# A change to a kernel

A Trainium2 kernel in raw Bass. Each change is traced through the code before it is run; then its result is given, and at the end why.

## The inputs

From the reference program:

~~~python
kernel_name = 'mk_gnn_resnorm_d2_gnn_r16_cf1a6d'
~~~

The reference program's inputs, by name, type and shape:

~~~text
x: float32 [6250, 128]
src: int32 [200000]
dst: int32 [200000]
edge_type_8: int32 [200000]
node_type_4: int32 [6250]
L0_gnn_W: float32 [128, 256]
L0_gnn_b: float32 [128]
L1_gnn_W_Q: float32 [4, 128, 128]
L1_gnn_W_K: float32 [4, 128, 128]
L1_gnn_W_V: float32 [4, 128, 128]
L1_gnn_W_edge: float32 [8, 128, 128]
L1_gnn_mu: float32 [8]
~~~

## The kernel

This version passes the check below. Parts that the changes do not touch are left out, as marked.

~~~python
from collections import namedtuple
from contextlib import ExitStack
import concourse.bass as bass
from concourse import mybir
ALU = mybir.AluOpType
ACT = mybir.ActivationFunctionType
AX = mybir.AxisListType.X
F32 = mybir.dt.float32
BF16 = mybir.dt.bfloat16
I32 = mybir.dt.int32
U32 = mybir.dt.uint32
P = 128
RUN = 8
COLS = 2 * RUN
BLOCK = COLS * P
WIN = 64
EDGE = WIN // 2
NW = 8
GCOLS = 16
# ... lines 20 to 29 left out
def gnn_kernel(nc, x, src, dst, etype, ntype, w0, b0, wq, wk, wv, we, mu, out):
    N, D = x.shape
    E = src.shape[0]
    NT = wq.shape[0]
    ET = we.shape[0]
    assert D == P and NT * D == 512 and ET * D == 1024
    TILES = -(-N // P)
    LAST = N - (TILES - 1) * P
    NPAD = TILES * P
    NBLK = -(-E // BLOCK)
# ... lines 40 to 43 left out
    NCOLS = -(-E // P)
    CBLKS = -(-NCOLS // P)
    CFULL = E // P
    CTAIL = E - CFULL * P
    NAT = CBLKS * P
    NGR = NAT // GCOLS
    KEYS = TILES * NW
# ... lines 51 to 56 stand in the diff
    COPY = 50
# ... lines 58 to 63 left out
    with ExitStack() as ctx:
        def sb(name, shape, dt=F32):
            return ctx.enter_context(nc.sbuf_tensor(name, shape, dt))
        def sem(name):
            return ctx.enter_context(nc.semaphore(name))
        table = nc.dram_tensor("kv_table", (NPAD * ET, 2 * D), F32, kind="Internal").ap()
        table_rows = table.rearrange("(n e) c -> n (e c)", e=ET)
# ... lines 71 to 76 stand in the diff
        picks = sb("picks", [P, TILES * P])
        q_tile = sb("q_tile", [P, 2, P])
        src_n = sb("src_n", [P, NAT], I32)
        et_n = sb("et_n", [P, NAT], I32)
        dst_n = sb("dst_n", [P, NAT], I32)
# ... lines 82 to 100 left out
        inverse = sb("inverse", [P, 1])
# ... lines 102 to 107 stand in the diff
        iota_s = sb("iota_s", [P, 2 * P])
        small_i = sb("small_i", [P, 2 * P], I32)
        col_i = sb("col_i", [P, CBLKS], I32)
        part_i = sb("part_i", [P, 1], I32)
        part_f = sb("part_f", [P, 4])
# ... lines 113 to 119 left out
        int_t = sb("int_t", [P, 2, P], I32)
# ... lines 121 to 123 left out
        slot_node = sb("slot_node", [P, NGR])
        keys_g = sb("keys_g", [P, 2, 2, GCOLS])
# ... lines 126 to 147 left out
        by_type = lambda t: t.rearrange("p (t d) -> p t d", d=D)
        ring_part = parts(ring, [0], SLOTS1 * COLS * 2 * D)
# ... lines 150 to 152 left out
        w0_s = ring_part(2 * D)
        x_tile = [ring_part(D) for _ in range(2)]
# ... lines 155 to 167 stand in the diff
        lo_nat, key_nat, rel_nat = (nat_part(NAT) for _ in range(3))
        lo_i, key_i = lo_nat.bitcast(I32), key_nat.bitcast(I32)
        picked = picks[:, :].bitcast(BF16).rearrange("p (k h s) -> p k h s", h=TILES, s=P)
        sums_part = parts(sums, [0], SUMS)
        x_parts = sums_part(TILES * TW // 2 + TILES % 2).bitcast(BF16)[:, 0:TILES * TW].rearrange("p (t c) -> p t c", c=TW)
        hot_key = sums_part(HOT_RING * KEYS // 2).bitcast(BF16).rearrange("p (r k) -> p r k", k=KEYS)
        hot_low = sums_part(HOT_RING * P // 2).bitcast(BF16).rearrange("p (r n) -> p r n", n=P)
# ... lines 175 to 180 stand in the diff
        slot_flat = [ring[:, u * COLS * 2 * D:(u + 1) * COLS * 2 * D] for u in range(4)] + [later_part(COLS * 2 * D)]
# ... lines 182 to 198 left out
        bank = [quads[i // 4][:, i % 4, :] for i in range(8)]
# ... lines 200 to 203 left out
        x_loaded = [sem(f"x_loaded{k}") for k in range(2)]
        gates_passed = sem("gates_passed")
        consts_ready = sem("consts_ready")
# ... lines 207 to 213 left out
        keys_nat = sem("keys_nat")
# ... lines 215 to 223 left out
        x_high = sem("x_high")
        x_rest = sem("x_rest")
        x_low = sem("x_low")
# ... lines 227 to 229 left out
        nat_ready = sem("nat_ready")
        tab_ps = sem("tab_ps")
        tab_copied = sem("tab_copied")
        keys_vec = sem("keys_vec")
        hot_ready = sem("hot_ready")
        pick_ps = sem("pick_ps")
        picked_ready = sem("picked_ready")
        slots_ps = sem("slots_ps")
        slots_vec = sem("slots_vec")
        nodes_ps = sem("nodes_ps")
        acc_added = sem("acc_added")
        tile_vec = sem("tile_vec")
        xT_ps = sem("xT_ps")
        xT_copied = sem("xT_copied")
# ... lines 244 to 254 left out
        k_ps = sem("k_ps")
# ... lines 256 to 269 stand in the diff
        l1_staged = sem("l1_staged")
# ... lines 271 to 331 left out
        def far_sweep(e, begin, body, end):
            e.wait_ge(general_ready, 1)
            tiles, runs = general(e, 2, FAR_TILES), general(e, 5, FAR_RUNS)
            with e.Fori(0, tiles) as i:
                begin(i)
# ... lines 337 to 359 stand in the diff
            blks = tile.rearrange("p (b e) -> p b e", e=P)
# ... lines 361 to 367 left out
        def _(sp):
# ... lines 369 to 374 left out
                sp.dma_start(w_s, w.rearrange("t i o -> i t o")).then_inc(L["weights"], 16)
# ... lines 376 to 382 stand in the diff
            tail = NPAD + EDGE
            sp.dma_start(q_dram[:, 0:EDGE], zeros[:, 0:EDGE]).then_inc(pads_stored, 16)
            sp.dma_start(q_dram[:, tail:ROWS1], zeros[:, 0:ROWS1 - tail]).then_inc(pads_stored, 16)
            sp.dma_start(x1_dram[0:EDGE, :], zeros[0:EDGE, :]).then_inc(pads_stored, 16)
# ... lines 387 to 392 stand in the diff
                for k in range(3):
# ... lines 394 to 398 left out
            def load_x(t, k, rows=P):
                sp.dma_start(x_tile[k][0:rows, :], x[bass.ds(t * P, rows), :]).then_inc(x_loaded[k], 16)
            def store(tile):
                sp.wait_ge(x1_ready, tile.t + 1)
                sp.dma_start(x1_dram[bass.ds(tile.t * P + EDGE, P), :], x1_tile[tile.k]).then_inc(x1_stored[tile.k], 16)
# ... lines 404 to 411 stand in the diff
            for t in range(TILES):
                if t == 12:
                    sp.wait_ge(digit_vec, DIGIT_OPS)
                    store_digits()
                if t + 1 < TILES:
# ... lines 417 to 425 stand in the diff
            sp.sem_inc(far_stored, 16)
            def begin(i):
                gate(sp, far_tiles_done, i + 1)
                at = i * FAR_TILE + EDGE
# ... lines 430 to 477 left out
        def _(pool):
# ... lines 479 to 489 left out
            pool.affine_select(out=identf[:, :], in_=identf[:, :], compare_op=ALU.not_equal, fill=1.0, base=0,
                               pattern=[[-1, P]], channel_multiplier=1).then_inc(consts_ready, 1)
            pool.memset(onesf[:, :], 1.0).then_inc(consts_ready, 1)
# ... lines 493 to 498 stand in the diff
                           allow_slow_non_contiguous=True).then_inc(L["small"], 16)
            pool.dma_start(ntype_i[0:LAST, TILES - 1:TILES], ntype[(TILES - 1) * P:N].rearrange("(p t) -> p t", t=1)
                           ).then_inc(L["small"], 16)
            pool.dma_start(mu_b[:, :], mu.rearrange("(a d) -> a d", a=1).broadcast_to([P, ET])).then_inc(L["small"], 16)
# ... lines 503 to 531 left out
            pool.tensor_scalar(spare_n[:, :], src_n[:, :], float(ET), None, ALU.mult).then_inc(pool_step, 1)
            pool.wait_ge(pool_step, 3)
# ... lines 534 to 544 stand in the diff
            pool.wait_ge(l1_start, 1)
            def far(it, c):
                gate(pool, far_done, it + 1)
                pool.tensor_copy(stage[:, :].bitcast(I32), key_f[:, bass.ds(c * 2, 2)]).then_inc(far_staged, 1)
                gate(pool, far_staged, it + 1)
                for j in range(2):
                    pool.indirect_dma_start(far_rows[:, j, :], None, table,
# ... lines 552 to 558 stand in the diff
# ... lines 559 to 563 left out
        def _(pe):
# ... lines 565 to 575 left out
# ... lines 576 to 583 stand in the diff
                pe.matmul(bank[3][:, 2 * P:2 * P + NGR], of_slot[:, :],
                          spread_base[:, :, :].rearrange("p b c -> p (b c)"), start=True, stop=True).then_inc(tab_ps, 1)
            def pick(n, c):
                if c % BATCH == 0:
                    pe.wait_ge(hot_ready, n * (GCOLS // BATCH) + (c // BATCH + 9))
# ... lines 589 to 609 stand in the diff
                pe.transpose(bank[5][:, 0:P], x_tile[tile.k], identf[:, :]).then_inc(xT_ps, 1)
            def transpose_mean(tile):
                pe.wait_ge(xT_copied, tile.t + 1)
                pe.wait_ge(mean_ready, tile.t + 1)
                pe.transpose(bank[5][:, P:2 * P], mean_s, identf[:, :]).then_inc(meanT_ps, 1)
            def first_product(tile):
                pe.wait_ge(meanT_copied, tile.t + 1)
                at = bank[5][:, 2 * P:3 * P]
# ... lines 618 to 620 left out
            def transpose_typed(tile):
                pe.wait_ge(typed_ready, tile.t + 1)
                pe.wait_ge(kw_low, tile.t + 1)
# ... lines 624 to 630 stand in the diff
                    mm = pe.matmul(bank[7][:, 0:P], wk_s[:, t, :], x1_typedT[:, t, :], start=(t == 0), stop=(t == NT - 1))
                mm.then_inc(k_ps, 1)
            def project_values(tile):
                for t in range(NT):
                    pe.matmul(bank[5][:, 0:P], x1_typedT[:, t, :], wv_s[:, t, :], start=(t == 0), stop=(t == NT - 1))
            def project_queries(tile):
                for t in range(NT):
                    mm = pe.matmul(bank[5][:, P:2 * P], wq_s[:, t, :], x1_typedT[:, t, :], start=(t == 0), stop=(t == NT - 1))
                mm.then_inc(q_ps, 1)
            def low_keys(tile):
                pe.wait_ge(weights_ready, 2 * NT + ET)
                pe.wait_ge(kT_ready, tile.t + 1)
# ... lines 643 to 686 stand in the diff
                gate(pe, gen_loaded, c * 16 + 16)
                with pe.Fori(0, pairs) as t:
                    gate(pe, gen_hot_ready, c * GEN_PAIRS + t + 1)
                    for o in range(2):
                        mm = pe.matmul(bank[4][:, o * (D + 1):(o + 1) * (D + 1)], gen_hot[:, o * P:(o + 1) * P],
                                       gen_rows[:, :], start=True, stop=True)
# ... lines 693 to 699 stand in the diff
            transpose_mean(last)
# ... lines 701 to 708 stand in the diff
# ... lines 709 to 715 left out
            def score(k):
                for g in range(4):
                    pe.wait_ge(keysT_ready, k.b * 4 + g + 1)
                    mm = pe.matmul(bank[g], queries[:, :], keysT[:, g, :], start=False, stop=True, skip_group_check=True)
# ... lines 720 to 797 left out
        def _(act):
# ... lines 799 to 818 left out
            act.activation(w0T[:, :, :], by_type(bank[2][:, 0:2 * P]), ACT.Copy).then_inc(w0_ready, 1)
# ... lines 820 to 831 stand in the diff
                               bank[c % 2][:, 0:KEYS].rearrange("p (h w) -> p h w", w=NW), ACT.Copy).then_inc(picked_ready, 1)
            def copy_x(tile):
                act.wait_ge(xT_ps, tile.t + 1)
                act.activation(xT, bank[5][:, 0:P], ACT.Copy).then_inc(xT_copied, 1)
            def copy_mean(tile):
                act.wait_ge(meanT_ps, tile.t + 1)
                act.activation(meanT, bank[5][:, P:2 * P], ACT.Copy).then_inc(meanT_copied, 1)
# ... lines 839 to 841 left out
            def copy_typed(tile):
                act.wait_ge(typedT_ps, tile.t + 1)
                act.activation(x1_typedT, by_type(bank[6]), ACT.Copy).then_inc(typedT_ready, 1)
            def copy_key(tile):
                act.wait_ge(k_ps, tile.t + 1)
# ... lines 847 to 878 stand in the diff
                copy_typed(tile)
                copy_key(tile)
# ... lines 881 to 933 left out
        def _(dve):
            steps = [0]
            def setup(ins):
                steps[0] += 1
                ins.then_inc(setup_vec, 1)
                dve.wait_ge(setup_vec, steps[0])
# ... lines 940 to 948 left out
            dve.tensor_scalar(part_t[:, 2:3], part_i[:, :], NW - 1, None, ALU.bitwise_and)
            dve.tensor_copy(part_t[:, 3:4], part_i[:, :])
# ... lines 951 to 956 stand in the diff
            dve.tensor_scalar(place_cols[:, 1:2], place_t, -8.0, None, ALU.add)
            dve.tensor_scalar(place_cols[:, 2:3], part_f[:, 2:3], -4.0, None, ALU.add)
            setup(dve.memset(place_cols[:, 3:4], 1.0))
            setup(dve.tensor_tensor(place_cols[:, 0:1], place_cols[:, 1:2], place_cols[:, 1:2], ALU.mult))
            setup(dve.scalar_tensor_tensor(place_cols[:, 0:1], place_cols[:, 2:3], place_cols[:, 2:3], place_cols[:, 0:1],
# ... lines 962 to 967 stand in the diff
            setup(dve.tensor_scalar(col_i[:, :], col_i[:, :], 4, None, ALU.arith_shift_right))
            dve.tensor_scalar(block_low[:, :], col_i[:, :], float(WIN), -float(EDGE), ALU.mult, ALU.add)
# ... lines 970 to 989 left out
            setup(dve.tensor_tensor(blks(check_b), blks(check_b), along(ok), ALU.mult))
# ... lines 991 to 999 stand in the diff
# ... lines 1000 to 1009 left out
            setup(dve.tensor_scalar(rel_nat, rel_nat, -1.0, float(NW), ALU.max, ALU.min))
# ... lines 1011 to 1019 stand in the diff
            dve.sem_inc(kw_low, 1)
# ... lines 1021 to 1034 stand in the diff
                for c in range(q * BATCH, (q + 1) * BATCH):
                    dve.tensor_scalar(hot_low[:, c % HOT_RING, :], iota_n[:, :], keys_g[:, par, 1, c:c + 1], None, ALU.is_equal)
                    ins = dve.tensor_scalar(hot_key[:, c % HOT_RING, :], iota_k[:, :], keys_g[:, par, 0, c:c + 1], None,
                                            ALU.is_equal)
                ins.then_inc(hot_ready, 1)
            def join_parts(n, par):
                y, rows = bank[2 + par], slot_rows[par]
                dve.wait_ge(slots_ps, n + 3)
                dve.tensor_copy(rows, y[:, 0:D + 1]).then_inc(slots_vec, 1)
# ... lines 1044 to 1059 stand in the diff
                dve.wait_ge(tile_vec, tile.t * TV + k)
            def mean(tile, added):
                dve.wait_ge(acc_added, added)
                node = acc[:, tile.t, :]
                dve.tensor_scalar(deg[:, 1:2], node[:, D:D + 1], 0.0, None, ALU.is_equal)
                tile_link(tile, dve.tensor_scalar(deg[:, 0:1], node[:, D:D + 1], 1.0, None, ALU.max), 1)
                tile_link(tile, dve.reciprocal(deg[:, 0:1], deg[:, 0:1]), 2)
                tile_link(tile, dve.tensor_scalar(mean_s, node[:, 0:D], deg[:, 0:1], None, ALU.mult), 3)
                dve.wait_ge(xT_copied, tile.t + 1)
                dve.scalar_tensor_tensor(mean_s, x_tile[tile.k], deg[:, 1:2], mean_s, ALU.mult, ALU.add).then_inc(mean_ready, 1)
            def relu(tile):
                dve.wait_ge(h_ps, tile.t + 1)
                tile_link(tile, dve.scalar_tensor_tensor(rows_f, bank[5][:, 2 * P:3 * P], 0.0, x_tile[tile.k], ALU.max, ALU.add), 4)
# ... lines 1073 to 1075 left out
            def normalise_x1(tile):
# ... lines 1077 to 1084 left out
                dve.tensor_tensor(x1_typed, x1_tile[tile.k].unsqueeze(1).broadcast_to([P, NT, D]), of_type, ALU.mult
# ... lines 1086 to 1093 stand in the diff
                if k == 0:
                    ins = dve.tensor_scalar(spare_n[:, :], dst_n[:, :], 3, 15, ALU.arith_shift_right, ALU.bitwise_and)
                elif k == 1:
                    ins = dve.tensor_scalar(X, spare_n[:, :], -2.0, 16.0, ALU.mult, ALU.add)
                elif k == 2:
                    ins = dve.tensor_scalar(spare_n[:, :], dst_n[:, :], 7, None, ALU.bitwise_and)
                elif k == 3:
                    ins = dve.tensor_scalar(Y, spare_n[:, :], -2.0, 8.0, ALU.mult, ALU.add)
                elif k == 4:
                    ins = dve.scalar_tensor_tensor(Z, X, 0.25, X, ALU.mult, ALU.mult)
                elif k == 5:
                    ins = dve.scalar_tensor_tensor(spare_b, Y, 0.25, Y, ALU.mult, ALU.mult)
                elif k == 7:
                    ins = dve.tensor_scalar(spare_b, dst_n[:, :], 0.0, FAR_PLACE, ALU.is_lt, ALU.mult)
# ... lines 1108 to 1139 stand in the diff
            stage_keys(1, 1)
            hot(1, 1, 0)
            hot(1, 1, 1)
            with dve.Fori(0, cols) as c:
                dve.tensor_scalar(gen_dst[:, :], dst_n[:, bass.ds(c, 1)], away[:, 1:2], None, ALU.add).then_inc(gen_vec, 1)
                gate(dve, gen_vec, c * (GEN_PAIRS + 1) + 1)
                with dve.Fori(0, pairs) as t:
# ... lines 1147 to 1149 left out
                    two = acc[:, bass.ds(t * 2, 2), :]
# ... lines 1151 to 1153 left out
                    dve.tensor_scalar(gen_dst[:, :], gen_dst[:, :], -2.0 * P, None, ALU.add).then_inc(gen_vec, 1)
# ... lines 1155 to 1165 stand in the diff
            def fresh():
# ... lines 1167 to 1314 left out
~~~

## The check

Each version is built for the chip and then run in the instruction-level simulator with its race detector on. The run must end, and the outputs must be finite and agree with the reference within bounds. A version can fail by a data race, a semaphore race, a deadlock, NaN or inf, wrong values, a read of memory that it has not written, or a refusal by the build. The simulator fills memory that was never written with NaN and refuses most reads of bytes that still belong to an earlier tile. The race detector takes semaphore waits and drains, with what follows from them, as order. Queue order serves between TensorE's matmuls and transposes, except in the row-tile case below; on another engine it does not order a compute instruction's write after an earlier compute instruction's read, whatever the distance. It also counts as data races, when nothing orders them, two engines on one PSUM bank and 32-partition quadrant, reads included; two matmuls from different row tiles of one tiling mode into one bank and quadrant; and two Pool instructions in which different Q7 cores both read or both write the same 16 partitions, the cores being counted from each operand's start partition. A wait on an engine's compute instruction covers its earlier compute instructions. Most reads of SBUF or PSUM bytes last written under another tensor's name are refused, padding included.

## Change 1, to the kernel above

~~~diff
--- before.py
+++ after.py
@@ -51,6 +51,8 @@
     MID = KEYS // 2
     FAR = 1000.0
     TW = 3 * D + 2
+    ND = TILES + 1
+    RUNS = 3
     AWAY = 1.0e6
     FAR_TILE = 125
     FAR_TILES = N // FAR_TILE
@@ -71,6 +73,7 @@
         x1_dram = nc.dram_tensor("x1_rows", (ROWS1, D), F32, kind="Internal").ap()
         q_dram = nc.dram_tensor("queries_t", (D, ROWS1), F32, kind="Internal").ap()
         digit_dram = nc.dram_tensor("digit_rows", (3, NBLK * BLOCK), BF16, kind="Internal").ap()
+        part_dram = nc.dram_tensor("x_part_rows", (NPAD, TW), BF16, kind="Internal").ap()
         y_dram = nc.dram_tensor("y_all", (2 * ROWS1, D), F32, kind="Internal").ap()
         SUMS = TILES * TW // 2 + TILES % 2 + HOT_RING * (KEYS + P) // 2 + 2 * (D + 1) + 4 * P
         sums = sb("sums", [P, SUMS])
@@ -102,6 +105,10 @@
         plan = sb("plan", [P, 4])
         away = sb("away", [P, 2])
         gen_dst = sb("gen_dst", [P, 1])
+        more_belongs = sb("more_belongs", [P, RUN * P // 2])
+        run_sums = sb("run_sums", [P, D + 1])
+        iota_g = sb("iota_g", [P, P])
+        pick_cols = sb("pick_cols", [P, 6])
         far_s = sb("far_s", [P, 10])
         iota_k = sb("iota_k", [P, KEYS], BF16)
         iota_n = sb("iota_n", [P, P], BF16)
@@ -155,13 +162,16 @@
         acc_flat = ring_part((TILES + 1) * (D + 1))
         acc = acc_flat.rearrange("p (t c) -> p t c", c=D + 1)
         x_nat = acc_flat[:, 0:TILES * D].rearrange("p (t d) -> p t d", d=D)
-        kv_flat = ring_part(2 * ET * 2 * D)
-        kv_rows = [kv_flat[:, k * ET * 2 * D:(k + 1) * ET * 2 * D].rearrange("p (e c) -> p e c", c=2 * D) for k in range(2)]
-        tail_flat = ring_part(7 * D)
+        kv_rows = ring_part(ET * 2 * D).rearrange("p (e c) -> p e c", c=2 * D)
+        tail_flat = ring_part(6 * D)
         x1_tile = [tail_flat[:, k * D:(k + 1) * D] for k in range(2)]
-        xT, meanT, kT, mean_s, v_rows = (tail_flat[:, k * D:(k + 1) * D] for k in range(2, 7))
+        xT, meanT, kT, mean_s = (tail_flat[:, k * D:(k + 1) * D] for k in range(2, 6))
         rows_f = ring_part(D)
-        check_a = kv_flat[:, NAT:2 * NAT]
+        near_flat = ring_part(2 * RUN * TW // 2)
+        near = [near_flat[:, 0:RUN * TW // 2], near_flat[:, RUN * TW // 2:], src_n[:, 0:RUN * TW // 2].bitcast(F32)]
+        near = [t.bitcast(BF16).rearrange("p (j c) -> p j c", c=TW) for t in near]
+        belongs = [t.bitcast(BF16).rearrange("p (j n) -> p j n", n=P) for t in (ring_part(RUN * P // 2), more_belongs[:, :])]
+        check_a = near_flat[:, 0:NAT]
         check_f = work[:, 0:NAT]
         check_b = work[:, NAT:2 * NAT]
         nat_part = parts(picks, [0], TILES * P)
@@ -175,6 +185,7 @@
         slot_rows = [sums_part(D + 1) for _ in range(2)]
         slot_hot = [sums_part(2 * P) for _ in range(2)]
         col_keys = work[:, 0:2 * NAT].rearrange("p (a c) -> p a c", c=NAT)
+        col_ids = col_keys[:, 0, :].bitcast(U32)
         x1_typed = by_type(work[:, 2 * NAT:2 * NAT + NT * D])
         x1_typedT = by_type(work[:, 2 * NAT + NT * D:2 * NAT + 2 * NT * D])
         later_part = parts(sums, [0], SUMS)
@@ -256,14 +267,18 @@
         q_ps = sem("q_ps")
         q_copied = sem("q_copied")
         q_stored = [sem(f"q_stored{k}") for k in range(2)]
-        v_copied = sem("v_copied")
         v_spread = sem("v_spread")
         kT_ready = sem("kT_ready")
         low_ps = sem("low_ps")
         high_ps = sem("high_ps")
         kw_low = sem("kw_low")
         kw_high = sem("kw_high")
-        row_stored = [sem(f"row_stored{k}") for k in range(2)]
+        row_stored = sem("row_stored")
+        parts_stored = sem("parts_stored")
+        run_rows = [sem(f"run_rows{u}") for u in range(RUNS)]
+        belongs_ready = sem("belongs_ready")
+        runs_ps = sem("runs_ps")
+        runs_vec = sem("runs_vec")
         l1_start = sem("l1_start")
         l1_rows = [sem(f"l1_rows{u}") for u in range(2 * SLOTS1)]
         l1_init = sem("l1_init")
@@ -337,23 +352,25 @@
                 with e.Fori(0, runs) as c:
                     body(i * FAR_RUNS + c, c)
                 end(i)
-        CONSTS = 11
+        CONSTS = 12
         key_j = check_a.bitcast(I32)[:, 0:KEYS]
         PAIRS = [-(-(TILES - v) // 2) for v in range(2)]
         FILLS0 = -(-NBLK // SLOTS1)
+        TABLES = 14
         KEY_BANK = (4, 5, 6, 4)
         PROB_BANK = (5, 6, 4, 5)
         DIGIT_OPS = 9
         DIGIT_STEP = 4
         def tile(t):
             return Tile(t, t % 2, t // 2)
+        DENSE = [0] + [2 * i - 1 for i in range(1, ND)]
+        def runs_of(i):
+            return 0 < i < ND - 1
+        def added(i):
+            return 1 + i + 2 * min(i - 1, ND - 2)
         def sweep(body):
-            for g in range(3):
-                body(g, None, None)
-            for t in range(TILES - 2):
-                body(2 * t + 3, tile(t), None)
-                body(2 * t + 4, None, tile(t))
-            body(NBLK - 1, tile(TILES - 2), None)
+            for i in range(ND):
+                body(i, tile(i - 3) if i >= 3 else None, tile(i - 2) if i >= 2 else None)
         def blk(b):
             return Block(b, b % 2, b % SLOTS1, b // SLOTS1) if 0 <= b < NBLK else None
         def load_columns(e, tile, dram, s):
@@ -376,7 +393,6 @@
             sp.wait_ge(pads_ready, 3)
             load_columns(sp, et_n, etype, L["etype"])
             for k in range(2):
-                sp.sem_inc(row_stored[k], 16)
                 sp.sem_inc(x1_stored[k], 16)
                 sp.sem_inc(q_stored[k], 16)
             sp.wait_ge(consts_ready, CONSTS)
@@ -387,6 +403,11 @@
             sp.dma_start(x1_dram[tail:ROWS1, :], zeros[0:ROWS1 - tail, :]).then_inc(pads_stored, 16)
             sp.wait_ge(general_ready, 1)
             y_base, first_base = general(sp, 3, NPAD), general(sp, 4, NPAD)
+            for c in range(TILES // 7):
+                sp.wait_ge(x_high, c + 1)
+                sp.wait_ge(x_low, 2 * c + 2)
+                sp.dma_start(part_dram[7 * c * P:(7 * c + 7) * P, :].rearrange("(t p) c -> p t c", p=P),
+                             x_parts[:, 7 * c:7 * c + 7, :]).then_inc(parts_stored, 16)
             def store_digits():
                 full = CBLKS - 1
                 rest = EDGE_COLS - full * P
@@ -404,8 +425,8 @@
                 sp.wait_ge(kw_low, tile.t + 2)
                 sp.wait_ge(kw_high, tile.t + 2)
                 sp.wait_ge(v_spread, tile.t + 2)
-                sp.dma_start(table_rows[bass.ds(tile.t * P, P), :], kv_rows[tile.k].rearrange("p e c -> p (e c)")
-                             ).then_inc(row_stored[tile.k], 16)
+                sp.dma_start(table_rows[bass.ds(tile.t * P, P), :], kv_rows.rearrange("p e c -> p (e c)")
+                             ).then_inc(row_stored, 16)
                 sp.wait_ge(q_copied, tile.t + 2)
                 sp.dma_start(q_dram[:, bass.ds(tile.t * P + EDGE, P)], q_tile[:, tile.k, :]).then_inc(q_stored[tile.k], 16)
             load_x(0, 0)
@@ -417,9 +438,9 @@
                     load_x(t + 1, (t + 1) % 2, P if t + 2 < TILES else LAST)
                 store(tile(t))
             for k in range(2):
-                sp.wait_ge(row_stored[k], 16 * PAIRS[k] + 16)
                 sp.wait_ge(x1_stored[k], 16 * PAIRS[k] + 16)
                 sp.wait_ge(q_stored[k], 16 * PAIRS[k] + 16)
+            sp.wait_ge(row_stored, 16 * TILES)
             sp.wait_ge(pads_stored, 64)
             sp.wait_ge(digits_stored, 96)
             sp.sem_inc(l1_start, 1)
@@ -493,6 +514,7 @@
             pool.memset(eps_col[:, :], LN_EPS).then_inc(consts_ready, 1)
             pool.memset(zeros[:, :], 0.0).then_inc(consts_ready, 1)
             pool.memset(x_parts[:, :, D:D + 1], 1.0).then_inc(consts_ready, 1)
+            pool.memset(x_parts[:, :, TW - 1:TW], 0.0).then_inc(consts_ready, 1)
             pool.iota(key_j[:, :], pattern=[[1, KEYS]], base=-MID, channel_multiplier=0).then_inc(consts_ready, 1)
             pool.memset(gen_rows[:, D:D + 1], 1.0).then_inc(consts_ready, 1)
             pool.dma_start(ntype_i[:, 0:TILES - 1], ntype[0:(TILES - 1) * P].rearrange("(t p) -> p t", p=P),
@@ -534,11 +556,17 @@
             pool.tensor_tensor(et_n[:, :], spare_n[:, :], et_n[:, :], ALU.add).then_inc(pool_step, 1)
             pool.wait_ge(pool_step, 4)
             pool.tensor_copy(key_f, et_n[:, :]).then_inc(keys_nat, 1)
-            for t in range(TILES):
-                pool.wait_ge(v_copied, t + 2)
-                pool.wait_ge(row_stored[t % 2], (t // 2 + 1) * 16)
-                pool.tensor_copy(kv_rows[t % 2][:, :, D:2 * D], v_rows.unsqueeze(1).broadcast_to([P, ET, D])
-                                 ).then_inc(v_spread, 1)
+            pool.wait_ge(keys_nat, 1)
+            pool.wait_ge(parts_stored, 16 * (TILES // 7))
+            pool.wait_ge(tab_copied, TABLES)
+            for k in range(2 * (ND - 2)):
+                if k >= RUNS:
+                    pool.wait_ge(runs_ps, k - RUNS + 1)
+                first = (2 + 2 * (k // 2)) * GCOLS + k % 2 * RUN
+                for j in range(RUN):
+                    pool.indirect_dma_start(near[k % RUNS][:, j, :], None, part_dram,
+                                            bass.IndirectOffsetOnAxis(ap=col_ids[:, first + j:first + j + 1], axis=0)
+                                            ).then_inc(run_rows[k % RUNS], 16)
             def gather(u, j, of):
                 pool.indirect_dma_start(kv_ring[u][:, j, :], None, table, bass.IndirectOffsetOnAxis(ap=of, axis=0)
                                         ).then_inc(l1_rows[2 * u + j // RUN], 16)
@@ -552,7 +580,6 @@
                                             bass.IndirectOffsetOnAxis(ap=stage[:, j:j + 1], axis=0)).then_inc(far_gathered, 16)
                 gate(pool, far_score_ps, it + 1)
                 pool.inc_swdge_sem([far_gathered], [32], mode="sub")
-            pool.wait_ge(keys_nat, 1)
             far_sweep(pool, lambda i: None, far, lambda i: None)
             pool.wait_ge(keys_ready, 4)
             for b in range(NBLK):
@@ -576,8 +603,8 @@
             pe.sem_inc(pick_ps, HOT_RING)
             pe.sem_inc(slots_ps, 2)
             def tables():
-                pe.wait_ge(nat_ready, 1)
                 for n, nat in enumerate((key_nat, lo_nat)):
+                    pe.wait_ge(nat_ready, n + 1)
                     for b in range(CBLKS):
                         at = b % 4 * P
                         tr = pe.transpose(bank[4 * n + b // 4][:, at:at + P], nat[:, b * P:(b + 1) * P], identf[:, :])
@@ -589,21 +616,33 @@
                 pe.wait_ge(picked_ready, n * GCOLS + (c + 1))
                 pe.matmul(bank[c % 2][:, 0:KEYS], hot_low[:, c % HOT_RING, :], hot_key[:, c % HOT_RING, :],
                           start=True, stop=True).then_inc(pick_ps, 1)
-            def slot_sum(g, par, h):
+            def slot_sum(i, h):
                 if h == 0:
-                    pe.wait_ge(picked_ready, g * GCOLS + (GCOLS + 2))
-                    pe.wait_ge(slots_vec, g * 3 + 3)
-                mm = pe.matmul(bank[2 + par][:, 0:3 * D + 1], picked[:, par, h, :], x_parts[:, h, 0:3 * D + 1],
+                    pe.wait_ge(picked_ready, i * GCOLS + (GCOLS + 2))
+                    pe.wait_ge(slots_vec, i * 3 + 3)
+                mm = pe.matmul(bank[2 + i % 2][:, 0:3 * D + 1], picked[:, i % 2, h, :], x_parts[:, h, 0:3 * D + 1],
                                start=(h == 0), stop=(h == TILES - 1))
                 if h == TILES - 1:
                     mm.then_inc(slots_ps, 1)
-            def node_sum(n, par):
-                pe.wait_ge(slots_vec, n * 3 + 9)
-                pe.wait_ge(acc_added, n + 1)
+            def node_sum(i):
+                pe.wait_ge(slots_vec, i * 3 + 9)
+                pe.wait_ge(acc_added, added(i) if i > 0 else 1)
+                if i >= 3:
+                    pe.wait_ge(kw_high, i - 1)
                 for o in range(2):
-                    mm = pe.matmul(bank[4][:, o * (D + 1):(o + 1) * (D + 1)], slot_hot[par][:, o * P:(o + 1) * P],
-                                   slot_rows[par], start=True, stop=True)
+                    mm = pe.matmul(bank[7][:, o * (D + 1):(o + 1) * (D + 1)], slot_hot[i % 2][:, o * P:(o + 1) * P],
+                                   slot_rows[i % 2], start=True, stop=True)
                 mm.then_inc(nodes_ps, 1)
+            def run_sum(i, h):
+                k = 2 * (i - 1) + h
+                pe.wait_ge(run_rows[k % RUNS], (k // RUNS + 1) * (16 * RUN))
+                pe.wait_ge(belongs_ready, k + 1)
+                if h == 0 and i > 1:
+                    pe.wait_ge(runs_vec, 3 * (i - 1))
+                for j in range(RUN):
+                    mm = pe.matmul(bank[4][:, 0:3 * D + 1], belongs[h][:, j, :], near[k % RUNS][:, j, 0:3 * D + 1],
+                                   start=(h == 0 and j == 0), stop=(h == 1 and j == RUN - 1))
+                mm.then_inc(runs_ps, 1)
             def transpose_x(tile):
                 pe.wait_ge(x_loaded[tile.k], (tile.turn + 1) * 16)
                 pe.wait_ge(q_copied, tile.t + 1)
@@ -624,7 +663,8 @@
                 for t in range(NT):
                     tr = pe.transpose(bank[6][:, t * P:(t + 1) * P], x1_typed[:, t, :], identf[:, :])
                 tr.then_inc(typedT_ps, 1)
-            def project_keys(tile):
+            def project_keys(tile, sums):
+                pe.wait_ge(acc_added, sums)
                 pe.wait_ge(typedT_ready, tile.t + 1)
                 pe.wait_ge(kw_high, tile.t + 1)
                 for t in range(NT):
@@ -643,44 +683,46 @@
                 pe.matmul(bank[6], kT, we_s[:, 0:4, :], start=True, stop=True).then_inc(low_ps, 1)
             def high_keys(tile):
                 pe.matmul(bank[7], kT, we_s[:, 4:8, :], start=True, stop=True).then_inc(high_ps, 1)
-            def l0(g, early, late):
-                par = g % 2
+            def l0(i, late, early):
                 for h in range(TILES):
-                    for c in range(GCOLS):
-                        if g + 1 < NBLK and c * 12 // 5 == h:
-                            pick(g + 1, c)
-                    if h == 8 and g > 0:
-                        node_sum(g - 1, 1 - par)
+                    if i + 1 < ND and h % 3 == 0 and h // 3 < GCOLS:
+                        pick(i + 1, h // 3)
+                    if h == 0 and runs_of(i):
+                        run_sum(i, 0)
+                    if h == 3 and i > 0:
+                        node_sum(i - 1)
+                    if late:
+                        if h == 8:
+                            transpose_typed(late)
+                        if h == 13:
+                            project_keys(late, added(i))
+                        if h == 16:
+                            project_values(late)
+                        if h == 19:
+                            project_queries(late)
+                        if h == 25:
+                            low_keys(late)
+                        if h == 28:
+                            high_keys(late)
+                    if h == 22 and runs_of(i):
+                        run_sum(i, 1)
                     if early:
-                        if h == 10:
+                        if h == 30:
                             transpose_x(early)
-                        if h == 26:
+                        if h == 35:
                             transpose_mean(early)
-                        if h == 36:
+                        if h == 40:
                             first_product(early)
-                    if late:
-                        if h == 6:
-                            transpose_typed(late)
-                        if h == 14:
-                            project_keys(late)
-                        if h == 17:
-                            project_values(late)
-                        if h == 20:
-                            project_queries(late)
-                        if h == 27:
-                            low_keys(late)
-                        if h == 31:
-                            high_keys(late)
-                    slot_sum(g, par, h)
+                    slot_sum(i, h)
             def late_part(tile):
                 transpose_typed(tile)
-                project_keys(tile)
+                project_keys(tile, added(ND))
                 project_values(tile)
                 project_queries(tile)
                 low_keys(tile)
                 high_keys(tile)
             tables()
-            pe.wait_ge(tab_copied, 9)
+            pe.wait_ge(tab_copied, TABLES)
             for c in range(GCOLS):
                 pick(0, c)
             with pe.Fori(0, cols) as c:
@@ -693,7 +735,7 @@
                     mm.then_inc(gen_ps, 1)
             pe.wait_ge(x_low, 2 * (TILES // 7))
             sweep(l0)
-            node_sum(NBLK - 1, 1)
+            node_sum(ND - 1)
             late_part(tile(TILES - 2))
             last = tile(TILES - 1)
             transpose_x(last)
@@ -701,8 +743,8 @@
             first_product(last)
             late_part(last)
             pe.wait_ge(keys_nat, 1)
-            pe.wait_ge(picked_ready, NBLK * GCOLS + 2)
-            pe.wait_ge(slots_vec, NBLK * 3 + 6)
+            pe.wait_ge(picked_ready, ND * GCOLS + 2)
+            pe.wait_ge(slots_vec, ND * 3 + 6)
             for b in range(CBLKS):
                 tr = pe.transpose(bank[b // 4][:, b % 4 * P:b % 4 * P + P], key_f[:, b * P:(b + 1) * P], identf[:, :])
                 if b % 4 == 3 or b == CBLKS - 1:
@@ -820,12 +862,18 @@
             act.sem_inc(picked_ready, 2)
             act.sem_inc(q_copied, 1)
             act.sem_inc(kw_high, 1)
-            act.sem_inc(v_copied, 1)
             def tables():
                 act.wait_ge(tab_ps, 1)
-                for n in range(2):
-                    for b in range(CBLKS // 4):
-                        act.activation(col_keys[:, n, b * 512:(b + 1) * 512], bank[4 * n + b], ACT.Copy).then_inc(tab_copied, 1)
+                by_half = lambda t: t.rearrange("p (g a e) -> p g a e", a=2, e=GCOLS)
+                for b in range(CBLKS // 4):
+                    low = 1 if b == 0 else 0
+                    at = slice(b * 512, (b + 1) * 512)
+                    act.activation(by_half(col_keys[:, 0, at])[:, :, 1, :], by_half(bank[b])[:, :, 1, :], ACT.Copy
+                                   ).then_inc(tab_copied, 1)
+                    act.activation(by_half(col_ids[:, at].bitcast(I32))[:, low:, 0, :], by_half(bank[b])[:, low:, 0, :], ACT.Copy
+                                   ).then_inc(tab_copied, 1)
+                    act.activation(col_keys[:, 1, at], bank[4 + b], ACT.Copy).then_inc(tab_copied, 1)
+                act.activation(col_keys[:, 0, 0:GCOLS], bank[0][:, 0:GCOLS], ACT.Copy).then_inc(tab_copied, 1)
             def take(n, c, par):
                 act.wait_ge(pick_ps, n * GCOLS + (HOT_RING + c + 1))
                 act.activation(picked[:, par, :, c * NW:(c + 1) * NW],
@@ -847,32 +895,33 @@
                 act.activation(kT, bank[7][:, 0:P], ACT.Copy).then_inc(kT_ready, 1)
             def copy_projected(tile):
                 act.wait_ge(q_ps, tile.t + 1)
-                act.wait_ge(v_spread, tile.t + 1)
-                act.activation(v_rows, bank[5][:, 0:P], ACT.Copy).then_inc(v_copied, 1)
+                if tile.t > 0:
+                    act.wait_ge(row_stored, tile.t * 16)
+                act.activation(kv_rows[:, :, D:2 * D], bank[5][:, 0:P].unsqueeze(1).broadcast_to([P, ET, D]), ACT.Copy
+                               ).then_inc(v_spread, 1)
                 act.wait_ge(q_stored[tile.k], (tile.turn + 1) * 16)
                 act.activation(q_tile[:, tile.k, :], bank[5][:, P:2 * P], ACT.Copy).then_inc(q_copied, 1)
             def copy_high(tile):
                 act.wait_ge(high_ps, tile.t + 1)
-                act.wait_ge(row_stored[tile.k], (tile.turn + 1) * 16)
-                act.activation(kv_rows[tile.k][:, 4:8, 0:D], by_type(bank[7]), ACT.Copy).then_inc(kw_high, 1)
-            def l0(g, early, late):
+                act.activation(kv_rows[:, 4:8, 0:D], by_type(bank[7]), ACT.Copy).then_inc(kw_high, 1)
+            def l0(i, late, early):
                 for c in range(GCOLS):
-                    if g + 1 < NBLK:
+                    if i + 1 < ND:
                         if c == 0:
-                            act.wait_ge(slots_ps, g + 2)
-                        take(g + 1, c, (g + 1) % 2)
-                    if early and c == 4:
-                        copy_x(early)
-                    if early and c == 11:
-                        copy_mean(early)
+                            act.wait_ge(slots_ps, i + 2)
+                        take(i + 1, c, (i + 1) % 2)
                     if late and c == 3:
                         copy_typed(late)
+                    if late and c == 5:
+                        copy_key(late)
                     if late and c == 7:
-                        copy_key(late)
+                        copy_projected(late)
                     if late and c == 10:
-                        copy_projected(late)
-                    if late and c == 14:
                         copy_high(late)
+                    if early and c == 11:
+                        copy_x(early)
+                    if early and c == 13:
+                        copy_mean(early)
                 if early:
                     deviation(early)
             def late_part(tile):
@@ -951,6 +1000,7 @@
             dve.tensor_scalar(int_t[:, 0, 8:9], part_i[:, :], 3, None, ALU.arith_shift_right)
             setup(dve.tensor_scalar(row_t, small_i[:, 0:P], 3, None, ALU.arith_shift_right))
             dve.tensor_copy(part_f[:, :], part_t)
+            dve.tensor_scalar(int_t[:, 0, 9:10], part_i[:, :], 4, 1, ALU.arith_shift_right, ALU.bitwise_and)
             place_t = int_t[:, 0, 8:9]
             setup(dve.tensor_scalar(place_t, place_t, 12, None, ALU.add))
             setup(dve.tensor_scalar(place_t, place_t, 15, None, ALU.bitwise_and))
@@ -962,6 +1012,12 @@
                                            ALU.mult, ALU.add))
             setup(dve.tensor_scalar(place_cols[:, :], place_cols[:, :], NEG, None, ALU.mult))
             dve.sem_inc(places_ready, 1)
+            dve.tensor_scalar(pick_cols[:, 4:5], part_f[:, 3:4], float(GCOLS), None, ALU.is_ge)
+            setup(dve.tensor_copy(pick_cols[:, 1:2], int_t[:, 0, 9:10]))
+            setup(dve.tensor_scalar(pick_cols[:, 0:1], pick_cols[:, 1:2], -1.0, 1.0, ALU.mult, ALU.add))
+            setup(dve.tensor_tensor(pick_cols[:, 2:3], pick_cols[:, 0:1], pick_cols[:, 4:5], ALU.mult))
+            dve.tensor_scalar(pick_cols[:, 3:4], pick_cols[:, 2:3], -1.0, 1.0, ALU.mult, ALU.add)
+            dve.tensor_scalar(pick_cols[:, 5:6], pick_cols[:, 0:1], FAR, None, ALU.mult)
             setup(dve.tensor_copy(of_slot[:, :], row_t))
             dve.tensor_scalar(of_slot[:, :], of_slot[:, :], part_f[:, 0:1], None, ALU.is_equal)
             dve.tensor_scalar(of_group[:, :], iota_s[:, 0:NAT // P // 2 + 2], part_f[:, 1:2], None, ALU.is_equal)
@@ -991,9 +1047,13 @@
             setup(dve.reduce_sum(plan[:, 0:1], check_b, AX))
             dve.sem_inc(inside_ready, 1)
             dve.wait_ge(L["src"], 48)
-            setup(dve.tensor_scalar(lo_i, src_n[:, :], P - 1, None, ALU.bitwise_and))
-            dve.tensor_copy(lo_nat, lo_i)
-            setup(dve.tensor_scalar(key_i, src_n[:, :], 4, -NW, ALU.arith_shift_right, ALU.bitwise_and))
+            sides = [(slice(0, P), 2), (slice(P, NAT), 0)]
+            dve.tensor_scalar(lo_i, src_n[:, :], P - 1, None, ALU.bitwise_and)
+            dve.tensor_scalar(check_b.bitcast(I32), dst_n[:, :], P - 1, None, ALU.bitwise_and)
+            dve.tensor_scalar(key_i, src_n[:, :], 4, -NW, ALU.arith_shift_right, ALU.bitwise_and)
+            for at, m in sides:
+                run = dve.tensor_scalar(check_a[:, at], src_n[:, at], pick_cols[:, m:m + 1], None, ALU.mult)
+            setup(run)
             setup(dve.tensor_scalar(key_nat, key_i, FAR, None, ALU.add))
             dve.wait_ge(inside_ps, 1)
             setup(dve.tensor_scalar(plan[:, 1:2], bank[1][:, 0:1], float(E), None, ALU.is_equal))
@@ -1011,9 +1071,23 @@
             setup(dve.scalar_tensor_tensor(key_nat, rel_nat, 0.0, key_nat, ALU.is_ge, ALU.mult))
             setup(dve.scalar_tensor_tensor(key_nat, rel_nat, float(NW), key_nat, ALU.is_lt, ALU.mult))
             setup(dve.scalar_tensor_tensor(key_nat, key_nat, -(FAR + MID), rel_nat, ALU.add, ALU.add))
+            for at, m in sides:
+                run = dve.scalar_tensor_tensor(key_nat[:, at], key_nat[:, at], pick_cols[:, m + 1:m + 2], check_a[:, at],
+                                               ALU.mult, ALU.add)
+            setup(run)
             groups_of = GCOLS // 2
             dve.tensor_tensor(spread_base[:, :, :], base_col[:, :].unsqueeze(2).broadcast_to([P, CBLKS, groups_of]),
                               of_group[:, :].unsqueeze(1).broadcast_to([P, CBLKS, groups_of]), ALU.mult).then_inc(nat_ready, 1)
+            dve.tensor_scalar(iota_g[:, :], iota_s[:, 0:P], away[:, 0:1], None, ALU.add)
+            for at, m in sides:
+                run = dve.tensor_scalar(lo_nat[:, at], lo_i[:, at], pick_cols[:, m + 1:m + 2], None, ALU.mult)
+            setup(run)
+            for at, m in sides:
+                run = dve.scalar_tensor_tensor(lo_nat[:, at], check_b.bitcast(I32)[:, at], pick_cols[:, m:m + 1], lo_nat[:, at],
+                                               ALU.mult, ALU.add)
+            setup(run)
+            setup(dve.tensor_scalar(check_b, dst_n[:, :], 0.0, pick_cols[:, 5:6], ALU.is_lt, ALU.mult))
+            dve.tensor_tensor(lo_nat, lo_nat, check_b, ALU.add).then_inc(nat_ready, 1)
             dve.sem_inc(hot_ready, 8)
             dve.sem_inc(slots_vec, 6)
             dve.sem_inc(acc_added, 1)
@@ -1021,14 +1095,18 @@
             cols, pairs = general_start(dve)
             dve.wait_ge(tab_ps, 1)
             at = (CBLKS - 1) * P
-            for n in range(2):
-                dve.tensor_copy(col_keys[:, n, at:at + P], bank[4 * n + 3][:, 0:P]).then_inc(tab_copied, 1)
+            by_half = lambda t: t.rearrange("p (g a e) -> p g a e", a=2, e=GCOLS)
+            dve.tensor_copy(by_half(col_keys[:, 0, at:at + P])[:, :, 1, :], by_half(bank[3][:, 0:P])[:, :, 1, :]
+                            ).then_inc(tab_copied, 1)
+            dve.tensor_copy(by_half(col_ids[:, at:at + P].bitcast(I32))[:, :, 0, :], by_half(bank[3][:, 0:P])[:, :, 0, :]
+                            ).then_inc(tab_copied, 1)
+            dve.tensor_copy(col_keys[:, 1, at:at + P], bank[7][:, 0:P]).then_inc(tab_copied, 1)
             dve.scalar_tensor_tensor(slot_node[:, :], bank[3][:, 2 * P:2 * P + NGR], part_f[:, 2:3], tile_base[:, :],
                                      ALU.add, ALU.subtract).then_inc(tab_copied, 1)
-            dve.wait_ge(tab_copied, 9)
+            dve.wait_ge(tab_copied, TABLES)
             def stage_keys(g, par):
                 dve.wait_ge(hot_ready, g * 4 + 4)
-                dve.tensor_copy(keys_g[:, par, :, :], col_keys[:, :, g * GCOLS:(g + 1) * GCOLS]).then_inc(keys_vec, 1)
+                dve.tensor_copy(keys_g[:, par, :, :], col_keys[:, :, DENSE[g] * GCOLS:(DENSE[g] + 1) * GCOLS]).then_inc(keys_vec, 1)
                 dve.wait_ge(keys_vec, g + 1)
             def hot(n, par, q):
                 dve.wait_ge(pick_ps, n * GCOLS + (q * BATCH + 4))
@@ -1044,16 +1122,35 @@
                 for p in range(1, 3):
                     dve.wait_ge(slots_vec, n * 3 + (p + 6))
                     dve.tensor_tensor(rows[:, 0:D], rows[:, 0:D], y[:, p * D + 1:(p + 1) * D + 1], ALU.add).then_inc(slots_vec, 1)
-            def place_slots(g, par):
-                node = slot_node[:, g:g + 1]
-                dve.tensor_scalar(slot_hot[par], iota_s[:, :], node, None, ALU.is_equal)
-            def add_nodes(g):
-                low = max(g - 1, 0) // 2
-                dve.wait_ge(nodes_ps, g + 1)
-                dve.wait_ge(acc_added, g + 1)
+            def place_slots(i):
+                b = DENSE[i]
+                dve.tensor_scalar(slot_hot[i % 2], iota_s[:, :], slot_node[:, b:b + 1], None, ALU.is_equal)
+            def add_nodes(i):
+                low = max(DENSE[i] - 1, 0) // 2
+                dve.wait_ge(nodes_ps, i + 1)
+                dve.wait_ge(acc_added, added(i) if i > 0 else 1)
                 two = acc[:, low:low + 2, :]
-                dve.tensor_tensor(two, two, bank[4][:, 0:2 * (D + 1)].rearrange("p (t c) -> p t c", c=D + 1), ALU.add
+                dve.tensor_tensor(two, two, bank[7][:, 0:2 * (D + 1)].rearrange("p (t c) -> p t c", c=D + 1), ALU.add
                                   ).then_inc(acc_added, 1)
+            def belong(i, h):
+                k = 2 * (i - 1) + h
+                if k >= 2:
+                    dve.wait_ge(runs_ps, k - 1)
+                first = 2 * i * GCOLS + h * RUN
+                dve.tensor_tensor(belongs[h], col_keys[:, 1, first:first + RUN].unsqueeze(2).broadcast_to([P, RUN, P]),
+                                  iota_g[:, :].unsqueeze(1).broadcast_to([P, RUN, P]), ALU.is_equal).then_inc(belongs_ready, 1)
+            def add_runs(i):
+                y = bank[4]
+                dve.wait_ge(runs_ps, 2 * i)
+                dve.wait_ge(acc_added, added(i))
+                dve.tensor_copy(run_sums[:, :], y[:, 0:D + 1]).then_inc(runs_vec, 1)
+                for p in range(1, 3):
+                    dve.wait_ge(runs_vec, 3 * (i - 1) + p)
+                    dve.tensor_tensor(run_sums[:, 0:D], run_sums[:, 0:D], y[:, p * D + 1:(p + 1) * D + 1], ALU.add
+                                      ).then_inc(runs_vec, 1)
+                dve.wait_ge(runs_vec, 3 * i)
+                for t, ps in ((i, slice(0, P - EDGE)), (i - 1, slice(P - EDGE, P))):
+                    dve.tensor_tensor(acc[ps, t, :], acc[ps, t, :], run_sums[ps, :], ALU.add).then_inc(acc_added, 1)
             TV = 6
             def tile_link(tile, ins, k):
                 ins.then_inc(tile_vec, 1)
@@ -1086,8 +1183,9 @@
                                   ).then_inc(typed_ready, 1)
             def copy_low(tile):
                 dve.wait_ge(low_ps, tile.t + 1)
-                dve.wait_ge(row_stored[tile.k], (tile.turn + 1) * 16)
-                dve.tensor_copy(kv_rows[tile.k][:, 0:4, 0:D], by_type(bank[6])).then_inc(kw_low, 1)
+                if tile.t > 0:
+                    dve.wait_ge(row_stored, tile.t * 16)
+                dve.tensor_copy(kv_rows[:, 0:4, 0:D], by_type(bank[6])).then_inc(kw_low, 1)
             def digit_op(k):
                 dve.wait_ge(*((digit_vec, k) if k else (keys_nat, 1)))
                 X, Y, Z = (digits[:, i, :] for i in range(3))
@@ -1108,32 +1206,35 @@
                 else:
                     ins = dve.tensor_tensor(Z, Z, spare_b, ALU.add)
                 ins.then_inc(digit_vec, 1)
-            def l0(g, early, late):
-                par = g % 2
-                if DIGIT_STEP <= g < DIGIT_STEP + DIGIT_OPS:
-                    digit_op(g - DIGIT_STEP)
-                if g > 0:
-                    join_parts(g - 1, 1 - par)
-                if g + 1 < NBLK:
-                    hot(g + 1, 1 - par, 2)
-                place_slots(g, par)
-                if g > 0:
-                    add_nodes(g - 1)
+            def l0(i, late, early):
+                if DIGIT_STEP <= i < DIGIT_STEP + DIGIT_OPS:
+                    digit_op(i - DIGIT_STEP)
+                if i > 0:
+                    join_parts(i - 1, (i - 1) % 2)
+                if runs_of(i + 1):
+                    belong(i + 1, 0)
+                if i > 0:
+                    add_nodes(i - 1)
                 if early:
-                    mean(early, g + 1)
-                if g + 1 < NBLK:
-                    hot(g + 1, 1 - par, 3)
-                if g + 2 < NBLK:
-                    stage_keys(g + 2, par)
-                    hot(g + 2, par, 0)
+                    mean(early, added(i))
+                if i + 1 < ND:
+                    hot(i + 1, (i + 1) % 2, 2)
+                    hot(i + 1, (i + 1) % 2, 3)
                 if late:
                     copy_low(late)
+                if runs_of(i):
+                    add_runs(i)
+                if runs_of(i + 1):
+                    belong(i + 1, 1)
+                place_slots(i)
+                if i + 2 < ND:
+                    stage_keys(i + 2, i % 2)
+                    hot(i + 2, i % 2, 0)
                 if early:
                     relu(early)
-                if g + 2 < NBLK:
-                    hot(g + 2, par, 1)
-                if early:
                     normalise_x1(early)
+                if i + 2 < ND:
+                    hot(i + 2, i % 2, 1)
             stage_keys(0, 0)
             for q in range(GCOLS // BATCH):
                 hot(0, 0, q)
@@ -1155,11 +1256,11 @@
                     gate(dve, gen_vec, c * (GEN_PAIRS + 1) + t + 2)
                 dve.sem_inc(gen_done, 1)
             sweep(l0)
-            join_parts(NBLK - 1, 1)
-            add_nodes(NBLK - 1)
+            join_parts(ND - 1, (ND - 1) % 2)
+            add_nodes(ND - 1)
             copy_low(tile(TILES - 2))
             last = tile(TILES - 1)
-            mean(last, NBLK + 1)
+            mean(last, added(ND))
             relu(last)
             normalise_x1(last)
             copy_low(last)
~~~

### Trace

1. Diff hunk by hunk.
- Constants ND = TILES+1 and RUNS = 3; new `part_dram`; SBUF `more_belongs`, `run_sums`, `iota_g`, `pick_cols`.
- Ring layout: one `kv_rows`, no `v_rows`, `near` (two in the ring, one in `src_n`), `belongs`, `check_a` moved into `near_flat`; `col_ids` over `col_keys[:, 0]`.
- Semaphores: `v_copied` goes, `row_stored` becomes single; `parts_stored`, `run_rows`, `belongs_ready`, `runs_ps`, `runs_vec` are added; CONSTS 12, TABLES 14.
- `sweep` has ND trips, with late tile i-3 and early tile i-2.
- SP stores `x_parts`, then single table rows. Pool adds a memset, drops the value spread, gathers the runs.
- PE: `tables`, `slot_sum`, `node_sum` on bank 7, `run_sum` on bank 4, `l0` with new positions of h.
- ACT: split tables, value spread, new positions of c. DVE: `pick_cols`, mixed keys, `belong`, `add_runs`, reordered `l0`.

2. Sizes. `CBLKS // 4` ACT copies plus one DVE block, with nine old table increments, give CBLKS = 13 and NAT = 1664. The old sweep had 2·TILES blocks. With 196608 < E ≤ 212992 and TILES divisible by 7, TILES = 49 and ND = 50 fit. DENSE is 0, 1, 3, ..., 97. TW = 386, so a near slot is 8·386/2 = 1544 words, inside `src_n`'s 1664. The ring total cannot be formed, since lines 150 to 152 are left out.

3. Do the table increments reach 14? ACT: 3 blocks × 3, plus the block-0 copy, is 10. DVE: three copies plus `slot_node` is 4. The sum is 14. ACT reads banks 0-2 and 4-6, DVE banks 3 and 7, so no bank is shared.

4. Are the mixed keys ordered? `pick_cols` 4 and 1 are covered by the `setup` on column 1; columns 3 and 5 by the following `setup(of_slot)`. `check_b` is rewritten after `setup(reduce_sum)`, and later after `setup(run)`. `lo_nat` ends with `.then_inc(nat_ready, 1)`, and PE waits `nat_ready, n + 1`, key first and low second. ACT overwrites `col_keys[:, 1]`, the bytes of `check_b`, only after `tab_ps`, which follows both transposes. Where `away` is written is in left-out lines.

5. Gathers. Slot k % 3 is refilled after `runs_ps` ≥ k-2, so run k-3 has been read. `run_rows` reaches (k//3+1)·128 before the read. That is the full count, which the Trainium skill's DMA page requires. `col_ids` are ready by `tab_copied` 14 and the rows by `parts_stored` 112. The last DVE read of `src_n` precedes `nat_ready`, so near[2] is not overwritten early by what is printed.

6. Is `acc` read too early by `add_nodes(1)`? It waits `added(1)` = 2, yet `add_runs(1)` takes `acc_added` to 4. The wait alone does not cover that write. Between them `join_parts(1)` issues a copy incrementing `slots_vec` and waits for that increment at p = 1, which covers every earlier DVE instruction. The suspicion ends there.

7. Bank 7. `node_sum(j)` waits `kw_high, j-1`; in trip i = j+1 the last high copy is of tile i-4, whose count is i-2 = j-1. `project_keys(late, added(i))` waits for `add_nodes(i-1)`: added(2) = 5 is 1 + 1 + 2 + 1. Bank 4 is reused after `runs_vec` 3(i-1). These agree.

8. Can each queue reach what the others need, now that `l0` is reordered? Take i = 2, the first trip with an early tile, tile 0.
DVE `l0(2)`: `join_parts(1)`, `belong(3, 0)`, `add_nodes(1)`, `mean(tile 0, 5)`, and only then `hot(3, 1, 2)` and `hot(3, 1, 3)`.
`mean` contains `dve.wait_ge(xT_copied, tile.t + 1)`, that is `xT_copied` ≥ 1, before its last instruction. The queue stops there until ACT's `copy_x(tile 0)` has run.

9. PE `l0(2)`: `if i + 1 < ND and h % 3 == 0 and h // 3 < GCOLS: pick(i + 1, h // 3)`. Pick 8 comes at h = 24. `transpose_x(early)`, which increments `xT_ps`, comes at h = 30.
`pick(3, 8)` waits `hot_ready` ≥ 3·4 + (8 // 4 + 9) = 23, taking BATCH = 4. `stage_keys`, which waits g·4+4 against a start of 8, agrees with four hot calls per block.
`hot_ready` starts at 8. Blocks 0, 1 and 2 add 12, giving 20. `hot(3, 1, 0)` and `hot(3, 1, 1)` from trip 1 give 22. The 23rd is `hot(3, 1, 2)`, which sits behind the `mean` wait. So PE stops at h = 24.

10. ACT closes a second loop. `copy_x(early)` stands at c == 11, after `take(3, 11)`. `take(3, 8)` waits `pick_ps` for pick 8, which PE has not issued. Even past that, `copy_x` waits `xT_ps` ≥ 1 from h = 30.
The chain is: DVE `mean` → ACT `copy_x` → PE `transpose_x` at h = 30 → PE `pick(3, 8)` at h = 24 → DVE `hot(3, 1, 2)` → DVE `mean`.

11. Could an initial increment of `xT_copied` free it? The printed ACT increments are to `picked_ready`, `q_copied` and `kw_high`; some lines are left out. But `transpose_mean` waits `xT_copied, tile.t + 1` before writing bank 5, the bank ACT reads for this tile. With a head start, that wait would admit a PE write against ACT's read of the same bank and quadrants, and `mean` could read `x_tile` before its load. The count must therefore mean this tile's copy.
In the kernel before the change, `hot(g+1, .., 2)` stood before `mean`. `transpose_x` was at h = 10 and `copy_x` at c == 4, so that order had no loop.

12. Is trip 2 reached? Trips 0 and 1 have no early tile, so `mean` is absent. `run_sum(1, 0)` has `belong(1, 0)` from trip 0. In trip 1 pick 8 at h = 24 waits for `hot(2, .., 2)`, which DVE issues after `add_nodes(0)`, fed at h = 3. `add_runs(1)` needs `run_sum(1, 1)` at h = 22, before pick 8. Both trips finish.

13. Weighing. Keys, gathers and banks close on their waits, apart from left-out lines. The circular wait in trip 2 depends on program order within three queues and holds on every schedule. No fault certain to come before it was found. The forecast is a hang in the dense sweep, with DVE at `xT_copied`, PE at `hot_ready` 23 and ACT at `pick_ps`.

Verdict before the run: it deadlocks (chance of passing: 4 in 100).

### Result

The version deadlocked.

~~~text
DeadlockException: Deadlock detected!
simulate(): machine quiescent with 29 timeline(s) still parked — deadlock:
  core 0 I-121: parked on SemWait { wait: SyncWait { sync_type: semaphore, id: 160, ant_name: Some("x1_ready"), wait_mode: sem_ge_imm, wait_value: Some(1), wait_reg: None }, receive_overhead_ns: 0 }
  core 0 I-1401: parked on SemWait { wait: SyncWait { sync_type: semaphore, id: 183, ant_name: Some("runs_ps"), wait_mode: sem_ge_imm, wait_value: Some(5), wait_reg: None }, receive_overhead_ns: 8 }
  core 0 I-23517: parked on SemWait { wait: SyncWait { sync_type: semaphore, id: 145, ant_name: Some("pick_ps"), wait_mode: sem_ge_imm, wait_value: Some(65), wait_reg: None }, receive_overhead_ns: 8 }
  core 0 I-27526: parked on SemWait { wait: SyncWait { sync_type: semaphore, id: 153, ant_name: Some("xT_copied"), wait_mode: sem_ge_imm, wait_value: Some(1), wait_reg: None }, receive_overhead_ns: 7 }
[cut]
~~~

## Trying a fix

Step 10 found this cycle. The message shows its DVE wait, `xT_copied` at 1, and ACT's `pick_ps` at 65, the wait of `take(3, 8)`. PE's wait is cut off. Issuing both hot batches before `mean` breaks the cycle and keeps the new PE and ACT positions.

~~~diff
--- before.py
+++ after.py
@@ -1216,9 +1216,9 @@
                 if i > 0:
                     add_nodes(i - 1)
-                if early:
-                    mean(early, added(i))
                 if i + 1 < ND:
                     hot(i + 1, (i + 1) % 2, 2)
                     hot(i + 1, (i + 1) % 2, 3)
+                if early:
+                    mean(early, added(i))
                 if late:
                     copy_low(late)
~~~

The moved batches need picks 3 and 7, at h = 9 and 21. What PE needs by then comes from `add_nodes` or earlier trips. Picks 8 to 11 then let ACT reach `copy_x`, with `transpose_x` at h = 30 and `copy_mean` after pick 13. No count or space changes. The remaining risk is a race, a wrong value or a left-out initial count that the deadlock hid; the printed waits close. Chance of passing: 80 in 100.

The patched version passed the check.

The pass confirms that the order of `hot` and `mean` closed the circle, and shows no second fault in the simulator; the patched version was not run on a chip. It cures the fault and adds no wait, but all of `mean` now stands behind the waits of those two batches. The forecast's "comes from `add_nodes` or earlier trips" is false: this trip's `join_parts`, takes and `copy_typed` count too. Its picks 3 and 7 rest on left-out HOT_RING and BATCH.

## Why change 1 failed

The rule is in the code: each queue stops at its own wait, so nothing behind that wait may be needed to meet it. The Trainium skill's hang page names unsatisfiable waits as a cause of hangs, so a chip would hang too.

Before the change, `transpose_x` at h == 10 and `copy_x` at c == 4 stood behind no pick or take of the next block later than 4, and DVE had issued the `hot` calls of 0 to 4 in earlier trips.

The trace in hindsight. Steps 8 to 10 decided it and hold. The park at `xT_copied` settles step 11's doubt over a head start, which rested on left-out ACT lines.

Step 2's sizes and BATCH = 4 are inferred from counts. Step 6 closed its suspicion about `add_nodes(1)`, and the run bears that out in the simulator: the patched version keeps the wait for `added(1)` = 2 and passes with the race detector on.

To carry over. When work is moved between positions in several engines' loops, take the first trip in which an optional part appears and list, for each queue, what must be issued before the increment that another queue awaits. A wait that ends late in the other queues' trips belongs behind the work that those queues need to get there.
